# Ordering of GpSimd work around the per-head value spread in a raw Bass FFN–attention–FFN kernel

A Trainium2 kernel in raw Bass, reviewed for correctness before it was run.

## The reference

~~~python
import numpy as np
import jax
import jax.numpy as jnp
def _softmax(x, axis=-1):
    return jax.nn.softmax(x, axis=axis)
def _gelu(x):
    return jax.nn.gelu(x, approximate=True)
def _silu(x):
    return jax.nn.silu(x)
def _sigmoid(x):
    return jax.nn.sigmoid(x)
def _layernorm(x, axis=-1, eps=1e-05):
    m = jnp.mean(x, axis=axis, keepdims=True)
    v = jnp.var(x, axis=axis, keepdims=True)
    return (x - m) / jnp.sqrt(v + eps)
def _scatter_add(tgt, idx, src, axis=0):
    return tgt.at[idx].add(src)
def _segment_sum(src, seg, n):
    return jax.ops.segment_sum(src, seg, n)
kernel_name = 'mk_macaron_d1_jaxref_r8_5af665'
def setup_inputs(seed: int=0):
    np.random.seed(seed)
    _w = jnp.asarray
    def _L0_attn_setup():
        import jax, jax.numpy as jnp
        import numpy as np
        EMBED_DIM = 128
        NUM_HEADS = 16
        HEAD_DIM = EMBED_DIM // NUM_HEADS
        def _sinusoid_pos_emb(seq_len, dim):
            pos = jnp.arange(seq_len, dtype=jnp.float32)
            idx = jnp.arange(dim // 2, dtype=jnp.float32)
            inv_freq = 1.0 / 10000.0 ** (2.0 * idx / dim)
            ang = pos[:, None] * inv_freq[None, :]
            return jnp.concatenate([jnp.sin(ang), jnp.cos(ang)], axis=-1)
        def _relative_shift(x):
            b, h, s, _ = x.shape
            x = jnp.pad(x, ((0, 0), (0, 0), (0, 0), (1, 0)))
            x = x.reshape(b, h, s + 1, s)
            return x[:, :, 1:, :].reshape(b, h, s, s)
        key = jax.random.key(seed)
        ks = jax.random.split(key, 12)
        D = EMBED_DIM
        sc = 1.0 / np.sqrt(D)
        inp = {'x': jax.random.normal(ks[0], (2, 256, D), dtype=jnp.float32)}
        for i, name in enumerate(['Wq', 'Wk', 'Wv', 'Wp', 'Wo']):
            inp[name] = jax.random.normal(ks[1 + i], (D, D), dtype=jnp.float32) * sc
            inp['b' + name[1].lower()] = jnp.zeros((D,), dtype=jnp.float32)
        inp['u'] = jax.random.normal(ks[6], (1, NUM_HEADS, 1, HEAD_DIM), dtype=jnp.float32) * 0.05
        inp['v'] = jax.random.normal(ks[7], (1, NUM_HEADS, 1, HEAD_DIM), dtype=jnp.float32) * 0.05
        return inp
    _L0_attn_in = _L0_attn_setup()
    def _L0_ffn_setup():
        import jax, jax.numpy as jnp
        import numpy as np
        LN_EPS = 1e-05
        def layer_norm(x, g, b):
            mu = jnp.mean(x, axis=-1, keepdims=True)
            var = jnp.mean(jnp.square(x - mu), axis=-1, keepdims=True)
            return (x - mu) * jax.lax.rsqrt(var + LN_EPS) * g + b
        def ternary_quant(w):
            scale = 1.0 / jnp.clip(jnp.mean(jnp.abs(w)), 1e-05)
            wq = jnp.clip(jnp.round(w * scale), -1.0, 1.0) / scale
            return w + jax.lax.stop_gradient(wq - w)
        key = jax.random.key(seed)
        ks = jax.random.split(key, 3)
        dim, hidden = (128, 512)
        B, S = (8, 128)
        x = jax.random.normal(ks[0], (B, S, dim), dtype=jnp.float32)
        w1 = jax.random.normal(ks[1], (hidden, dim), dtype=jnp.float32) * 0.02
        w2 = jax.random.normal(ks[2], (dim, hidden), dtype=jnp.float32) * 0.02
        return {'x': x, 'ln1_g': jnp.ones((dim,), jnp.float32), 'ln1_b': jnp.zeros((dim,), jnp.float32), 'w1': w1, 'b1': jnp.zeros((hidden,), jnp.float32), 'ln2_g': jnp.ones((hidden,), jnp.float32), 'ln2_b': jnp.zeros((hidden,), jnp.float32), 'w2': w2, 'b2': jnp.zeros((dim,), jnp.float32)}
    _L0_ffn_in = _L0_ffn_setup()
    _d = {'L0_attn_x': _L0_attn_in['x'], 'L0_attn_Wq': _L0_attn_in['Wq'], 'L0_attn_bq': _L0_attn_in['bq'], 'L0_attn_Wk': _L0_attn_in['Wk'], 'L0_attn_bk': _L0_attn_in['bk'], 'L0_attn_Wv': _L0_attn_in['Wv'], 'L0_attn_bv': _L0_attn_in['bv'], 'L0_attn_Wp': _L0_attn_in['Wp'], 'L0_attn_bp': _L0_attn_in['bp'], 'L0_attn_Wo': _L0_attn_in['Wo'], 'L0_attn_bo': _L0_attn_in['bo'], 'L0_attn_u': _L0_attn_in['u'], 'L0_attn_v': _L0_attn_in['v'], 'L0_ffn_ln1_g': _L0_ffn_in['ln1_g'], 'L0_ffn_ln1_b': _L0_ffn_in['ln1_b'], 'L0_ffn_w1': _L0_ffn_in['w1'], 'L0_ffn_b1': _L0_ffn_in['b1'], 'L0_ffn_ln2_g': _L0_ffn_in['ln2_g'], 'L0_ffn_ln2_b': _L0_ffn_in['ln2_b'], 'L0_ffn_w2': _L0_ffn_in['w2'], 'L0_ffn_b2': _L0_ffn_in['b2']}
    _x0 = _d['L0_attn_x']
    _d['L0_attn_x'] = jax.random.normal(jax.random.fold_in(jax.random.key(seed), 1), (4, 512, 128), dtype=_x0.dtype)
    del _x0
    return _d
def reference(L0_attn_x, L0_attn_Wq, L0_attn_bq, L0_attn_Wk, L0_attn_bk, L0_attn_Wv, L0_attn_bv, L0_attn_Wp, L0_attn_bp, L0_attn_Wo, L0_attn_bo, L0_attn_u, L0_attn_v, L0_ffn_ln1_g, L0_ffn_ln1_b, L0_ffn_w1, L0_ffn_b1, L0_ffn_ln2_g, L0_ffn_ln2_b, L0_ffn_w2, L0_ffn_b2):
    def _L0_attn_ref(x, Wq, bq, Wk, bk, Wv, bv, Wp, bp, Wo, bo, u, v):
        import jax, jax.numpy as jnp
        import numpy as np
        EMBED_DIM = 128
        NUM_HEADS = 16
        HEAD_DIM = EMBED_DIM // NUM_HEADS
        def _sinusoid_pos_emb(seq_len, dim):
            pos = jnp.arange(seq_len, dtype=jnp.float32)
            idx = jnp.arange(dim // 2, dtype=jnp.float32)
            inv_freq = 1.0 / 10000.0 ** (2.0 * idx / dim)
            ang = pos[:, None] * inv_freq[None, :]
            return jnp.concatenate([jnp.sin(ang), jnp.cos(ang)], axis=-1)
        def _relative_shift(x):
            b, h, s, _ = x.shape
            x = jnp.pad(x, ((0, 0), (0, 0), (0, 0), (1, 0)))
            x = x.reshape(b, h, s + 1, s)
            return x[:, :, 1:, :].reshape(b, h, s, s)
        B, S, D = x.shape
        H, P = (NUM_HEADS, HEAD_DIM)
        def heads(t):
            return t.reshape(B, S, H, P).transpose(0, 2, 1, 3)
        q = heads(x @ Wq + bq)
        k = heads(x @ Wk + bk)
        val = heads(x @ Wv + bv)
        pos = _sinusoid_pos_emb(S, D) @ Wp + bp
        pos = pos.reshape(S, H, P).transpose(1, 0, 2)
        content_score = jnp.einsum('bhsp,bhtp->bhst', q + u, k)
        pos_score = jnp.einsum('bhsp,htp->bhst', q + v, pos)
        pos_score = _relative_shift(pos_score)
        score = (content_score + pos_score) / jnp.sqrt(jnp.float32(P))
        weights = jax.nn.softmax(score, axis=-1)
        out = jnp.einsum('bhst,bhtp->bhsp', weights, val)
        out = out.transpose(0, 2, 1, 3).reshape(B, S, D)
        return out @ Wo + bo
    def _L0_ffn_ref(x, ln1_g, ln1_b, w1, b1, ln2_g, ln2_b, w2, b2):
        import jax, jax.numpy as jnp
        import numpy as np
        LN_EPS = 1e-05
        def layer_norm(x, g, b):
            mu = jnp.mean(x, axis=-1, keepdims=True)
            var = jnp.mean(jnp.square(x - mu), axis=-1, keepdims=True)
            return (x - mu) * jax.lax.rsqrt(var + LN_EPS) * g + b
        def ternary_quant(w):
            scale = 1.0 / jnp.clip(jnp.mean(jnp.abs(w)), 1e-05)
            wq = jnp.clip(jnp.round(w * scale), -1.0, 1.0) / scale
            return w + jax.lax.stop_gradient(wq - w)
        h = layer_norm(x, ln1_g, ln1_b)
        h = jnp.einsum('bsd,hd->bsh', h, ternary_quant(w1)) + b1
        h = jax.nn.gelu(h, approximate=False)
        h = layer_norm(h, ln2_g, ln2_b)
        out = jnp.einsum('bsh,dh->bsd', h, ternary_quant(w2)) + b2
        return out
    x = L0_attn_x
    x = x + 0.5 * _L0_ffn_ref(_layernorm(x, axis=-1), L0_ffn_ln1_g, L0_ffn_ln1_b, L0_ffn_w1, L0_ffn_b1, L0_ffn_ln2_g, L0_ffn_ln2_b, L0_ffn_w2, L0_ffn_b2)
    x = x + _L0_attn_ref(_layernorm(x, axis=-1), L0_attn_Wq, L0_attn_bq, L0_attn_Wk, L0_attn_bk, L0_attn_Wv, L0_attn_bv, L0_attn_Wp, L0_attn_bp, L0_attn_Wo, L0_attn_bo, L0_attn_u, L0_attn_v)
    x = x + 0.5 * _L0_ffn_ref(_layernorm(x, axis=-1), L0_ffn_ln1_g, L0_ffn_ln1_b, L0_ffn_w1, L0_ffn_b1, L0_ffn_ln2_g, L0_ffn_ln2_b, L0_ffn_w2, L0_ffn_b2)
    return x
_drawn_inputs = setup_inputs
def setup_inputs(seed=0):
    import zlib
    import numpy as np
    out = dict(_drawn_inputs(seed))
    spreads = {'L0_attn_bq': (0.0, 0.717),
     'L0_attn_bk': (0.0, 0.8),
     'L0_attn_bv': (0.0, 0.1),
     'L0_attn_bp': (0.0, 0.8),
     'L0_attn_bo': (0.0, 0.1),
     'L0_ffn_ln1_g': (1.0, 0.2),
     'L0_ffn_ln1_b': (0.0, 0.275),
     'L0_ffn_b1': (0.0, 0.1),
     'L0_ffn_ln2_g': (1.0, 0.2),
     'L0_ffn_ln2_b': (0.0, 0.284),
     'L0_ffn_b2': (0.0, 0.1)}
    factors = {'L0_attn_u': 8.0, 'L0_attn_v': 8.0}
    for name, (base, spread) in spreads.items():
        noise = np.random.default_rng([zlib.crc32(name.encode()), seed]).standard_normal(out[name].shape)
        drawn = base * np.exp(spread * noise) if base else spread * noise
        out[name] = jnp.asarray(drawn.astype(out[name].dtype))
    for name, factor in factors.items():
        out[name] = (out[name] * factor).astype(out[name].dtype)
    return out
~~~

## The kernel before

This version failed with a data race:

~~~text
RaceCondition: Serialization hazard (Pool instruction with Q7 core 2 reading SBUF partitions 32-47 then Pool instruction with Q7 core 0 reading SBUF partitions 32-47): the earlier instruction is Pool instruction #93 and engine Pool is only synchronized with Pool instructions through #77 when the current instruction issues; two Q7 cores both reading, or both writing, the same 16 SBUF partitions at the same time can corrupt data and hang the Pool engine (seen on trn2 hardware). Make the Pool engine wait for the earlier instruction's completion before it issues the current one.
Earlier instruction:
I-602 :  PL TensorTensor out=[dt.float32@x_set+1920:[[2048, 128], [1, 128]]] in=[dt.float32@x_set+1920:[[2048, 128], [1, 128]], dt.float32@bo_row_set:[[128, 128], [1, 128]]] op=AluOpType.add  update:S[x_bo]++1
Current instruction:
I-606 :  PL TensorCopy out=[dt.float32@v_diag_set+131080:[[4096, 32], [32, 64], [1, 8]]] in=[dt.float32@v_rep_set+262144:[[8192, 32], [128, 64], [1, 8]]]  update:S[v_diag_ready]++1
~~~

~~~python
from contextlib import ExitStack
import numpy as np
import concourse.bass as bass
from concourse import mybir
F32 = mybir.dt.float32
F16 = mybir.dt.float16
U32 = mybir.dt.uint32
ALU = mybir.AluOpType
ACT = mybir.ActivationFunctionType
AX = mybir.AxisListType
B, S, D = 4, 512, 128
H, HP = 16, 8
HID = 512
NT = B * S // 128
HC = HID // 128
NI = 8
NQ = S // 4 // NI
NG = S // NI
KB = S // 32
EPS = 1e-5
SCALE = float(HP) ** -0.5
SB = 4
ZW = 2 * S - NI
ZB0 = S - NI + 2
LOADS = 16
def macaron_kernel(nc, ins, out):
    (x_d, wq_d, bq_d, wk_d, bk_d, wv_d, bv_d, wp_d, bp_d, wo_d, bo_d, u_d, v_d,
     g1_d, lb1_d, w1_d, b1_d, g2_d, lb2_d, w2_d, b2_d, embT_d, ident_d) = ins
    qs_dram = nc.dram_tensor("qs_scratch", (D, 2, 3, B * S), F16, kind="Internal").ap()
    qc_dram = nc.dram_tensor("qc_scratch", (D, 4, B * S), F16, kind="Internal").ap()
    kc_dram = nc.dram_tensor("kc_scratch", (D, 4, B, S), F16, kind="Internal").ap()
    z_dram = nc.dram_tensor("z_scratch", (D, 2, 3, 2 * S), F16, kind="Internal").ap()
    at_dram = nc.dram_tensor("attn_scratch", (H, HP, 16, 128), F32, kind="Internal").ap()
    with ExitStack() as ctx:
        def sb(name, shape, dt=F32):
            return ctx.enter_context(nc.sbuf_tensor(name, shape, dt))
        def sem(name):
            return ctx.enter_context(nc.semaphore(name))
        x = sb("x", [128, NT, D])
        xT = sb("xT", [128, B * S])
        xh = sb("xh", [128, 4, D])
        ident = sb("ident", [128, 128])
        ones = sb("ones", [128, 128])
        w1T = sb("w1T", [128, HID])
        w2T = sb("w2T", [128, HC, D])
        w2g = sb("w2g", [128, HC, D])
        b1row = sb("b1row", [128, HID])
        half_const = sb("half_const", [128, D])
        bo_row = sb("bo_row", [128, D])
        wo_sb = sb("wo_sb", [128, D])
        cols = sb("cols", [128, 32])
        minus_half = sb("minus_half", [128, 4])
        stat = sb("stat", [128, 2, 6])
        mv = sb("mv", [128, NT, 2])
        rs = sb("rs", [128, NT])
        gstat = sb("gstat", [128, 2, 6])
        gmv = sb("gmv", [128, NT, 2])
        grs = sb("grs", [128, NT])
        stage_q = sb("stage_q", [128, 2, 3, B * S], F16)
        stage_c = sb("stage_c", [128, 2, B * S], F16)
        stage_k = sb("stage_k", [128, 2, S], F16)
        stage_z = sb("stage_z", [128, 2, 3, ZW], F16)
        probs = sb("probs", [128, 4, S])
        negmax = sb("negmax", [128, 8])
        rowsum = sb("rowsum", [128, H * NQ])
        pT = sb("pT", [128, 2, NQ, S])
        v_rep = sb("v_rep", [128, B * KB, D])
        v_diag = sb("v_diag", [128, 2, B * KB, 4, HP])
        o_sb = sb("o_sb", [128, 2, 128])
        ps = [ctx.enter_context(nc.psum_tensor(f"ps{i}", [128, 512], F32)) for i in range(8)]
        pTf = pT[:, :, :, :].rearrange("p a q s -> p (a q s)")
        wq_sb, wk_sb, wv_sb, wp_sb = (pTf[:, 128 * n:128 * n + 128] for n in range(4))
        embT = pTf[:, 512:1024]
        bv_row = pTf[:, 1024:1152]
        qf = pTf[:, 2048:3072].rearrange("p (a n) -> p a n", a=2)
        kf = pTf[:, 3072:3584]
        pf = pTf[:, 3584:4096]
        half = pTf[:, 4096:4096 + 6 * 1024].bitcast(F16).rearrange("p (a n) -> p a n", a=6)
        uh, ul, vh, vl, kh, kl = (half[:, n, :] for n in range(6))
        zs = pTf[:, 10240:12288].bitcast(F16).rearrange("p (a n) -> p a n", a=4)
        v_sb = pTf[:, 12288:14336].rearrange("p (t n) -> p t n", t=NT)
        w1_sb = pTf[:, 14336:14848].rearrange("p (c n) -> p c n", c=HC)
        w2_sb = pTf[:, 14848:15360]
        tern = pTf[:, 15360:16384].rearrange("p (a n) -> p a n", a=2)
        tmp_t = pTf[:, 4096:5120].rearrange("p (a n) -> p a n", a=2)
        lb2_rep = pTf[:, 5120:5632].rearrange("p (c n) -> p c n", c=HC)
        b2_row = pTf[:, 5632:5760]
        vrf = v_rep[:, :, :].rearrange("p a n -> p (a n)")
        hs = vrf[:, 0:1024].rearrange("p (a n) -> p a n", a=2)
        ge = vrf[:, 1024:2560].rearrange("p (a n) -> p a n", a=3)
        gn = vrf[:, 2560:3584].rearrange("p (a n) -> p a n", a=2)
        gT = vrf[:, 3584:4608].rearrange("p (a n) -> p a n", a=2)
        attnT = pTf[:, 0:2048]
        rec = pTf[:, 2048:2304]
        recx = pTf[:, 4096:6144].rearrange("p (q h e) -> p q h e", q=NQ, h=H)
        g1c, lb1c, bqc, uc, vc, bkc, bpc = (cols[:, n:n + 1] for n in range(7))
        quc, qvc = cols[:, 7:8], cols[:, 8:9]
        g2c, lb2c = cols[:, 9:13], cols[:, 13:17]
        wsum, wclip, wscale, wstep = (cols[:, n:n + 2] for n in (17, 19, 21, 23))
        x_in = sem("x_in")
        weights_in = sem("weights_in")
        qkv_weights_in = sem("qkv_weights_in")
        ones_set = sem("ones_set")
        wsum_ready = sem("wsum_ready")
        wtotal_ready = sem("wtotal_ready")
        dve_step = sem("dve_step")
        tern_ready = sem("tern_ready")
        tern_turned = sem("tern_turned")
        w1_ready = sem("w1_ready")
        w2_ready = sem("w2_ready")
        lb2_ready = sem("lb2_ready")
        const_summed = sem("const_summed")
        const_ready = sem("const_ready")
        bias_cols_ready = sem("bias_cols_ready")
        stage_zero = sem("stage_zero")
        ln = [{n: sem(f"{n}{f}") for n in ("stat", "mean", "rstd0_", "rstd", "xhat", "turned", "xT")}
              for f in range(3)]
        ff = [{n: sem(f"{n}{f}") for n in ("hid", "hid_biased", "gelu", "gstat", "gmean", "gvar", "grstd",
                                          "gnorm", "gturned", "gT", "ffn", "x_const", "x_new")}
              for f in range(2)]
        pos_mm = sem("pos_mm")
        pos_f = sem("pos_f")
        pos_split = sem("pos_split")
        zs_zero = sem("zs_zero")
        q_mm = sem("q_mm")
        k_mm = sem("k_mm")
        v_mm = sem("v_mm")
        q_f = sem("q_f")
        k_f = sem("k_f")
        q_high = sem("q_high")
        q_split = sem("q_split")
        k_high = sem("k_high")
        k_split = sem("k_split")
        v_ready = sem("v_ready")
        v_rep_in = sem("v_rep_in")
        scratch_out = sem("scratch_out")
        staged = [sem("staged_even"), sem("staged_odd")]
        v_diag_ready = sem("v_diag_ready")
        v_diag_zero = sem("v_diag_zero")
        scores_ready = sem("scores_ready")
        max_ready = sem("max_ready")
        probs_ready = sem("probs_ready")
        pT_ready = sem("pT_ready")
        av_ready = sem("av_ready")
        o_ready = sem("o_ready")
        o_out = sem("o_out")
        attn_in = sem("attn_in")
        rec_ready = sem("rec_ready")
        recx_ready = sem("recx_ready")
        rec_turned = sem("rec_turned")
        attn_scaled = sem("attn_scaled")
        wo_mm = sem("wo_mm")
        x_bo = sem("x_bo")
        x_attn = sem("x_attn")
        out_done = sem("out_done")
        x_of = [x_in, ff[0]["x_new"], x_attn]
        def x_made(eng, f, t):
            eng.wait_ge(x_of[f], 16 * B if f == 0 else t + 1)
        block = ctx.enter_context(nc.Block())
        def row(ap, n):
            return bass.AP(ap.tensor, ap.offset, [[0, 128], [1, n]])
        def col(ap):
            return ap.rearrange("(p a) -> p a", a=1)
        @block.sync
        def _(sp):
            xv = x_d.rearrange("b (t p) d -> b p t d", p=128)
            for b in range(B):
                sp.dma_start(x[:, 4 * b:4 * b + 4, :], xv[b]).then_inc(x_in, 16)
            sp.wait_ge(pos_split, 2)
            for t, kind, src in ((0, 0, 0), (1, 0, 2), (0, 1, 0), (1, 1, 1), (0, 2, 2), (1, 2, 3)):
                sp.dma_start(z_dram[:, t, kind, :], zs[:, src, :]).then_inc(scratch_out, 16)
            for b in range(B):
                c = slice(b * S, (b + 1) * S)
                sp.wait_ge(q_split, b + 1)
                for t, src in ((0, uh), (1, uh), (2, ul), (3, ul)):
                    sp.dma_start(qc_dram[:, t, c], src[:, c]).then_inc(scratch_out, 16)
                for t, kind, src in ((0, 0, vl), (0, 1, vh), (1, 1, vh)):
                    sp.dma_start(qs_dram[:, t, kind, c], src[:, c]).then_inc(scratch_out, 16)
                n = (NI - 1) * NG
                for t, kind, src in ((1, 0, vl), (0, 2, vh), (1, 2, vh)):
                    sp.dma_start(qs_dram[:, t, kind, b * S:b * S + n],
                                 src[:, b * S + NG:(b + 1) * S]).then_inc(scratch_out, 16)
                    sp.dma_start(qs_dram[:, t, kind, b * S + n:(b + 1) * S],
                                 src[:, b * S + 1:b * S + 1 + NG]).then_inc(scratch_out, 16)
                sp.wait_ge(k_split, b + 1)
                for t, src in ((0, kh), (1, kl), (2, kh), (3, kl)):
                    sp.dma_start(kc_dram[:, t, b, :], src[:, c]).then_inc(scratch_out, 16)
            sp.wait_ge(ff[0]["x_new"], NT)
            sp.wait_ge(v_ready, NT)
            vr = v_rep[:, :, :].rearrange("p (t k) n -> p t k n", k=4)
            for quad in range(4):
                for kq in range(4):
                    sp.dma_start(vr[32 * quad:32 * quad + 32, :, kq, :],
                                 v_sb[32 * kq:32 * kq + 32, :, :]).then_inc(v_rep_in, 16)
            n_scratch = 6 + B * (4 + 3 + 6 + 4)
            sp.wait_ge(scratch_out, 16 * n_scratch)
            sp.wait_ge(stage_zero, 4)
            def stage(h, par):
                q_rows = qs_dram.rearrange("(h p) t k n -> h (p t) k n", p=HP)[h]
                c_rows = qc_dram.rearrange("(h p) t n -> h (p t) n", p=HP)[h]
                k_rows = kc_dram.rearrange("(h p) t b n -> h b (p t) n", p=HP)[h]
                z_rows = z_dram.rearrange("(h p) t k n -> h (p t) k n", p=HP)[h]
                done = staged[par]
                for ii in range(NI):
                    i = NI - 1 - ii
                    src = q_rows.rearrange("r k (b m) -> r (k b) m", b=B)[:, :, i * NG:(i + 1) * NG]
                    dst = stage_q[16 * ii:16 * ii + 16, par, :, :].rearrange(
                        "r k (b m) -> r (k b) m", b=B)[:, :, i * NG:(i + 1) * NG]
                    sp.dma_start(dst, src).then_inc(done, 16)
                for b in range(B):
                    sp.dma_start(stage_c[32 * b:32 * b + 32, par, b * S:(b + 1) * S],
                                 c_rows[:, b * S:(b + 1) * S]).then_inc(done, 16)
                sp.dma_start(stage_k[:, par, :], k_rows).then_inc(done, 16)
                for kind, lo, hi in ((0, 0, ZW), (1, 0, S), (2, ZB0, ZW)):
                    zr = z_rows[:, kind, :]
                    src = bass.AP(zr.tensor, zr.offset + lo, [[1, NI]] + [list(zr.ap[0])] + [[1, hi - lo]])
                    sp.dma_start(stage_z[:, par, kind, lo:hi], src).then_inc(done, 16)
            stage(0, 0)
            stage(1, 1)
            sp.wait_ge(scores_ready, NQ)
            stage(2, 0)
            def send_o(h, par):
                sp.wait_ge(o_ready, h + 1)
                sp.dma_start(at_dram[h].rearrange("p j n -> j p n"),
                             o_sb[:, par, :]).then_inc(o_out, 16)
            with sp.Fori(0, (H - 4) // 2) as it:
                for k in range(2):
                    par = (3 + k) % 2
                    sp.wait_ge(scores_ready, (it * 2 + (2 + k)) * NQ)
                    stage(it * 2 + (3 + k), par)
                    send_o(it * 2 + k, k)
            sp.wait_ge(scores_ready, (H - 2) * NQ)
            stage(H - 1, 1)
            for h in range(H - 4, H):
                send_o(h, h % 2)
            sp.wait_ge(o_out, 16 * H)
            sp.dma_start(attnT, at_dram.rearrange("h p j n -> (h p) (j n)")).then_inc(attn_in, 16)
            ov = out.rearrange("b (t p) d -> (b t) p d", p=128)
            for t in range(NT):
                sp.wait_ge(ff[1]["x_new"], t + 1)
                sp.dma_start(ov[t], x[:, t, :]).then_inc(out_done, 16)
            sp.wait_ge(out_done, 16 * NT)
        @block.gpsimd
        def _(pool):
            nc.gpsimd.memset(ones[:, :], 1.0).then_inc(ones_set, 1)
            nc.gpsimd.memset(minus_half[:, :], -0.5).then_inc(ones_set, 1)
            pool.wait_ge(ones_set, 2)
            nc.gpsimd.memset(zs[:, :, :], 0.0).then_inc(zs_zero, 1)
            def ln_rstd(f):
                s = ln[f]
                for g in range(B):
                    var, r = mv[:, 4 * g:4 * g + 4, 1], rs[:, 4 * g:4 * g + 4]
                    pool.wait_ge(s["mean"], 4 * g + 4)
                    m, a = (1.0, EPS) if f == 1 else (1 + EPS, EPS * EPS)
                    nc.gpsimd.tensor_scalar(r, var, m, a, ALU.mult, ALU.add).then_inc(s["rstd0_"], 1)
                    pool.wait_ge(s["rstd0_"], g + 1)
                    nc.gpsimd.tensor_tensor(r, r, minus_half[:, :], ALU.pow).then_inc(s["rstd"], 1)
            def ffn_small(f):
                s = ff[f]
                for t in range(NT):
                    if t % 4 == 0:
                        pool.wait_ge(ln[2 * f]["xhat"], t + 4)
                    if t == 0 and f == 0:
                        pool.wait_ge(const_ready, 1)
                    nc.gpsimd.tensor_tensor(x[:, t, :], x[:, t, :], half_const[:, :], ALU.add)\
                        .then_inc(s["x_const"], 1)
                    pool.wait_ge(s["gmean"], t + 1)
                    r = grs[:, t:t + 1]
                    nc.gpsimd.tensor_scalar(r, gmv[:, t, 1:2], 1.0, EPS, ALU.mult, ALU.add)\
                        .then_inc(s["gvar"], 1)
                    pool.wait_ge(s["gvar"], t + 1)
                    nc.gpsimd.tensor_tensor(r, r, minus_half[:, 0:1], ALU.pow).then_inc(s["grstd"], 1)
            ln_rstd(0)
            for par in range(2):
                nc.gpsimd.memset(stage_q[:, par, :, :].bitcast(U32), 0).then_inc(stage_zero, 1)
                nc.gpsimd.memset(stage_c[:, par, :].bitcast(U32), 0).then_inc(stage_zero, 1)
            nc.gpsimd.memset(v_diag[:, :, :, :, :], 0.0).then_inc(v_diag_zero, 1)
            ffn_small(0)
            ln_rstd(1)
            for t in range(NT):
                if t % 4 == 0:
                    pool.wait_ge(ln[1]["xhat"], t + 4)
                nc.gpsimd.tensor_tensor(x[:, t, :], x[:, t, :], bo_row[:, :], ALU.add).then_inc(x_bo, 1)
            def spread_v(h, par):
                for quad in range(4):
                    q = slice(32 * quad, 32 * quad + 32)
                    nc.gpsimd.tensor_copy(v_diag[q, par, :, quad, :],
                                          v_rep[q, :, bass.ds(h * HP, HP)]).then_inc(v_diag_ready, 1)
            pool.wait_ge(v_diag_zero, 1)
            pool.wait_ge(v_rep_in, 16 * 16)
            spread_v(0, 0)
            spread_v(1, 1)
            with pool.Fori(0, (H - 2) // 2) as it:
                for k in range(2):
                    pool.wait_ge(av_ready, it * 2 + (k + 1))
                    spread_v(it * 2 + (2 + k), k)
            ln_rstd(2)
            ffn_small(1)
        @block.scalar
        def _(act):
            loads = [(w1_sb, w1_d.rearrange("(c p) d -> p c d", p=128)), (w2_sb, w2_d),
                     (ident[:, :], ident_d), (g1c, col(g1_d)), (lb1c, col(lb1_d)),
                     (b1row[:, :], row(b1_d, HID)), (b2_row, row(b2_d, D)), (bo_row[:, :], row(bo_d, D))]
            for c in range(HC):
                for dst, src in ((g2c, g2_d), (lb2c, lb2_d)):
                    loads.append((dst[:, c:c + 1], col(src[c * 128:(c + 1) * 128])))
            for dst, src in loads:
                act.dma_start(dst, src).then_inc(weights_in, 16)
            loads = ((wp_sb, wp_d), (embT, embT_d), (wq_sb, wq_d), (wk_sb, wk_d), (wv_sb, wv_d),
                     (wo_sb[:, :], wo_d), (bv_row, row(bv_d, D)), (bqc, col(bq_d)), (bkc, col(bk_d)),
                     (bpc, col(bp_d)), (uc, u_d.rearrange("a h b p -> (a b h p)").rearrange("(p a) -> p a", a=1)),
                     (vc, v_d.rearrange("a h b p -> (a b h p)").rearrange("(p a) -> p a", a=1)))
            for dst, src in loads:
                act.dma_start(dst, src).then_inc(qkv_weights_in, 16)
            act.wait_ge(weights_in, 16 * 16)
            act.wait_ge(ones_set, 1)
            for c in range(HC):
                nc.scalar.activation(lb2_rep[:, c, :], ones[:, :], ACT.Copy, scale=lb2c[:, c:c + 1])\
                    .then_inc(lb2_ready, 1)
            act.wait_ge(tern_turned, 1)
            nc.scalar.activation(w1T[:, :], ps[0][:, :], ACT.Copy, scale=wstep[:, 0:1]).then_inc(w1_ready, 1)
            def ln_evac(f):
                s = ln[f]
                for g in range(B):
                    act.wait_ge(s["turned"], 4 * g + 4)
                    dst, src = xT[:, g * 512:(g + 1) * 512], ps[6 + g % 2][:, :]
                    if f == 1:
                        nc.scalar.activation(dst, src, ACT.Copy).then_inc(s["xT"], 1)
                    else:
                        nc.scalar.activation(dst, src, ACT.Identity, scale=g1c, bias=lb1c).then_inc(s["xT"], 1)
            def ffn(f):
                s = ff[f]
                for n in range(NT + 3):
                    if n < NT:
                        act.wait_ge(s["hid_biased"], n + 1)
                        if n >= 3:
                            act.wait_ge(s["gnorm"], n - 2)
                        nc.scalar.activation(ge[:, n % 3, :], hs[:, n % 2, :], ACT.Gelu).then_inc(s["gelu"], 1)
                    t = n - 3
                    if t >= 0:
                        act.wait_ge(s["gturned"], t + 1)
                        if t >= 2:
                            act.wait_ge(s["ffn"], t - 1)
                        nc.scalar.activation(gT[:, t % 2, :], ps[2 + t % 2][:, :], ACT.Copy).then_inc(s["gT"], 1)
            ln_evac(0)
            act.wait_ge(qkv_weights_in, 16 * 12)
            act.wait_ge(pos_mm, 1)
            nc.scalar.activation(pf, ps[5][:, :], ACT.Identity, bias=bpc).then_inc(pos_f, 1)
            ffn(0)
            ln_evac(1)
            for b in range(B):
                act.wait_ge(q_mm, b + 1)
                act.wait_ge(bias_cols_ready, 2)
                if b:
                    act.wait_ge(q_split, b)
                    act.wait_ge(k_split, b)
                nc.scalar.activation(qf[:, 0, :], ps[0][:, :], ACT.Identity, scale=SCALE, bias=quc).then_inc(q_f, 1)
                nc.scalar.activation(qf[:, 1, :], ps[0][:, :], ACT.Identity, scale=SCALE, bias=qvc).then_inc(q_f, 1)
                act.wait_ge(k_mm, b + 1)
                nc.scalar.activation(kf, ps[1][:, :], ACT.Identity, bias=bkc).then_inc(k_f, 1)
            def exp_tile(h, q):
                act.wait_ge(max_ready, h * NQ + (q + 1))
                if not (isinstance(h, int) and h * NQ + q < 4):
                    act.wait_ge(pT_ready, h * NQ + (q - 3))
                nc.scalar.activation(probs[:, q % 4, :], ps[q % SB][:, :], ACT.Exp,
                                     bias=negmax[:, q % 8:q % 8 + 1],
                                     accum_out=rowsum[:, bass.ds(h * NQ + q, 1)]).then_inc(probs_ready, 1)
            def take_o(h, par):
                act.wait_ge(av_ready, h + 1)
                if not (isinstance(h, int) and h < 2):
                    act.wait_ge(o_out, (h - 1) * 16)
                nc.scalar.activation(o_sb[:, par, :], ps[4 + par][:, 0:128], ACT.Copy).then_inc(o_ready, 1)
            for h in range(2):
                for q in range(NQ):
                    exp_tile(h, q)
            for h in range(2, 4):
                for q in range(NQ):
                    exp_tile(h, q)
                    if q == 3:
                        take_o(h - 2, h % 2)
            with act.Fori(0, (H - 4) // 2) as it:
                for k in range(2):
                    for q in range(NQ):
                        exp_tile(it * 2 + (4 + k), q)
                        if q == 3:
                            take_o(it * 2 + (2 + k), k)
            for h in (H - 2, H - 1):
                take_o(h, h % 2)
            ln_evac(2)
            ffn(1)
        @block.vector
        def _(dve):
            steps = [0]
            def chain(ins):
                ins.then_inc(dve_step, 1)
                steps[0] += 1
                dve.wait_ge(dve_step, steps[0])
            def ln_stat(f, t):
                s = ln[f]
                x_made(dve, f, t)
                nc.vector.bn_stats(stat[:, t % 2, :], x[:, t, :]).then_inc(s["stat"], 1)
                dve.wait_ge(s["stat"], t + 1)
                nc.vector.bn_aggr(mv[:, t, :], stat[:, t % 2, :]).then_inc(s["mean"], 1)
            def ln_xhat(f, t):
                s = ln[f]
                dve.wait_ge(s["rstd"], t // 4 + 1)
                if t >= 4:
                    dve.wait_ge(s["turned"], t - 3)
                nc.vector.tensor_scalar(xh[:, t % 4, :], x[:, t, :], mv[:, t, 0:1], rs[:, t:t + 1],
                                        ALU.subtract, ALU.mult).then_inc(s["xhat"], 1)
            for t in range(NT):
                ln_stat(0, t)
            dve.wait_ge(weights_in, 16 * 16)
            nc.vector.tensor_reduce(wsum[:, 0:1], w1_sb, AX.XY, ALU.add,
                                    apply_absolute_value=True)
            nc.vector.tensor_reduce(wsum[:, 1:2], w2_sb, AX.X, ALU.add,
                                    apply_absolute_value=True).then_inc(wsum_ready, 1)
            dve.wait_ge(wtotal_ready, 1)
            chain(nc.vector.tensor_scalar(wclip, ps[4][:, 0:2], 1.0 / (D * HID), 1e-5, ALU.mult, ALU.max))
            chain(nc.vector.reciprocal(wscale, wclip))
            chain(nc.vector.reciprocal(wstep, wscale))
            for n, w in enumerate((w1_sb.rearrange("p c n -> p (c n)"), w2_sb)):
                sc = wscale[:, n:n + 1]
                nc.vector.tensor_scalar(tmp_t[:, 0, :], w, sc, 0.5, ALU.mult, ALU.is_gt)
                chain(nc.vector.tensor_scalar(tmp_t[:, 1, :], w, sc, -0.5, ALU.mult, ALU.is_lt))
                nc.vector.tensor_tensor(tern[:, n, :], tmp_t[:, 0, :], tmp_t[:, 1, :], ALU.subtract)\
                    .then_inc(tern_ready, 1)
                dve.wait_ge(tern_ready, n + 1)
            for t in range(NT):
                ln_xhat(0, t)
            dve.wait_ge(tern_turned, 2)
            for c in range(HC):
                nc.vector.tensor_scalar(w2T[:, c, :], ps[1][:, c * 128:(c + 1) * 128], wstep[:, 1:2], None,
                                        ALU.mult)
                ins = nc.vector.tensor_scalar(w2g[:, c, :], ps[1][:, c * 128:(c + 1) * 128], wstep[:, 1:2],
                                              g2c[:, c:c + 1], ALU.mult, ALU.mult)
            ins.then_inc(w2_ready, 1)
            dve.wait_ge(const_summed, 1)
            chain(nc.vector.tensor_tensor(half_const[:, :], ps[4][:, 0:128], b2_row, ALU.add))
            nc.vector.tensor_scalar(half_const[:, :], half_const[:, :], 0.5, None, ALU.mult)\
                .then_inc(const_ready, 1)
            dve.wait_ge(qkv_weights_in, 16 * 12)
            for dst, src in ((quc, uc), (qvc, vc)):
                chain(nc.vector.tensor_tensor(dst, bqc, src, ALU.add))
                nc.vector.tensor_scalar(dst, dst, SCALE, None, ALU.mult).then_inc(bias_cols_ready, 1)
            dve.wait_ge(pos_f, 1)
            dve.wait_ge(zs_zero, 1)
            chain(nc.vector.tensor_copy(zs[:, 0, 0:S], pf))
            nc.vector.tensor_copy(zs[:, 2, S + 1:2 * S], zs[:, 0, 0:S - 1]).then_inc(pos_split, 1)
            chain(nc.vector.tensor_tensor(zs[:, 1, 0:S], pf, zs[:, 0, 0:S], ALU.subtract))
            nc.vector.tensor_copy(zs[:, 3, S + 1:2 * S], zs[:, 1, 0:S - 1]).then_inc(pos_split, 1)
            def ffn(f, between=lambda t: None):
                s = ff[f]
                for n in range(NT + 6):
                    if n < NT:
                        dve.wait_ge(s["hid"], n + 1)
                        if n >= 2:
                            dve.wait_ge(s["gelu"], n - 1)
                        nc.vector.tensor_tensor(hs[:, n % 2, :], ps[n % 2][:, :], b1row[:, :], ALU.add)\
                            .then_inc(s["hid_biased"], 1)
                    t = n - 1
                    if 0 <= t < NT:
                        dve.wait_ge(s["gelu"], t + 1)
                        nc.vector.bn_stats(gstat[:, t % 2, :], ge[:, t % 3, :]).then_inc(s["gstat"], 1)
                    t = n - 4
                    if 0 <= t < NT:
                        dve.wait_ge(s["ffn"], t + 1)
                        dve.wait_ge(s["x_const"], t + 1)
                        nc.vector.scalar_tensor_tensor(x[:, t, :], ps[4 + t % 2][:, 0:128], 0.5, x[:, t, :],
                                                       ALU.mult, ALU.add).then_inc(s["x_new"], 1)
                    t = n - 1
                    if 0 <= t < NT:
                        dve.wait_ge(s["gstat"], t + 1)
                        nc.vector.bn_aggr(gmv[:, t, :], gstat[:, t % 2, :]).then_inc(s["gmean"], 1)
                    t = n - 2
                    if 0 <= t < NT:
                        dve.wait_ge(s["grstd"], t + 1)
                        if t >= 2:
                            dve.wait_ge(s["gturned"], t - 1)
                        nc.vector.tensor_scalar(gn[:, t % 2, :], ge[:, t % 3, :], gmv[:, t, 0:1],
                                                grs[:, t:t + 1], ALU.subtract, ALU.mult).then_inc(s["gnorm"], 1)
                    if 0 <= n - 5 < NT:
                        between(n - 5)
            ffn(0, lambda t: ln_stat(1, t))
            for t in range(NT):
                ln_xhat(1, t)
            tok = lambda ap: ap.rearrange("p (g i) -> p i g", i=NI)
            for b in range(B):
                c = slice(b * S, (b + 1) * S)
                for n, (hi, lo) in enumerate(((uh, ul), (vh, vl))):
                    dst = lambda a: a[:, c].rearrange("p (i g) -> p i g", i=NI)
                    dve.wait_ge(q_f, 2 * b + n + 1)
                    nc.vector.tensor_copy(dst(hi), tok(qf[:, n, :])).then_inc(q_high, 1)
                    dve.wait_ge(q_high, 2 * b + n + 1)
                    ins = nc.vector.tensor_tensor(dst(lo), tok(qf[:, n, :]), dst(hi), ALU.subtract)
                ins.then_inc(q_split, 1)
                dve.wait_ge(k_f, b + 1)
                nc.vector.tensor_copy(kh[:, c], kf).then_inc(k_high, 1)
                dve.wait_ge(k_high, b + 1)
                nc.vector.tensor_tensor(kl[:, c], kf, kh[:, c], ALU.subtract).then_inc(k_split, 1)
                for t in range(4 * b, 4 * b + 4):
                    dve.wait_ge(v_mm, t + 1)
                    nc.vector.tensor_tensor(v_sb[:, t, :], ps[2 + t % 2][:, 0:128], bv_row, ALU.add)\
                        .then_inc(v_ready, 1)
            dve.wait_ge(scratch_out, 16 * (6 + B * 17))
            dve.wait_ge(v_rep_in, 16 * 16)
            def row_max(h, q):
                dve.wait_ge(scores_ready, h * NQ + (q + 1))
                nc.vector.tensor_reduce(negmax[:, q % 8:q % 8 + 1], ps[q % SB][:, :], AX.X, ALU.max,
                                        negate=True).then_inc(max_ready, 1)
            def turn(h, par, q):
                dve.wait_ge(probs_ready, h * NQ + (q + 1))
                if q == 0 and not (isinstance(h, int) and h < 2):
                    dve.wait_ge(av_ready, h - 1)
                nc.vector.transpose(pT[:, par, q, :], probs[:, q % 4, :]).then_inc(pT_ready, 1)
            def head(h, par, first=False):
                for q in range(NQ):
                    row_max(h, q)
                    if q >= 2:
                        turn(h, par, q - 2)
                    elif not first:
                        turn(h - 1, 1 - par, NQ - 2 + q)
            head(0, 0, True)
            head(1, 1)
            with dve.Fori(0, (H - 2) // 2) as it:
                for k in range(2):
                    head(it * 2 + (2 + k), k)
            turn(H - 1, 1, NQ - 2)
            turn(H - 1, 1, NQ - 1)
            dve.wait_ge(probs_ready, H * NQ)
            dve.wait_ge(av_ready, H)
            nc.vector.reciprocal(rec, rowsum[:, :]).then_inc(rec_ready, 1)
            dve.wait_ge(rec_ready, 1)
            src = rec.rearrange("p (h q) -> p q h", q=NQ)
            for e in range(HP):
                ins = nc.vector.tensor_copy(recx[:, :, :, e], src)
            ins.then_inc(recx_ready, 1)
            dve.wait_ge(attn_in, 16)
            av = attnT.rearrange("p (b j q i) -> p q j b i", b=B, j=4, q=NQ)
            for q in range(NQ):
                dve.wait_ge(rec_turned, q // 4 + 1)
                r = ps[q // 4][:, (q % 4) * 128:(q % 4 + 1) * 128].rearrange("p (j b i) -> p j b i", j=4, b=B)
                ins = nc.vector.tensor_tensor(av[:, q], av[:, q], r, ALU.mult)
            ins.then_inc(attn_scaled, 1)
            for t in range(NT):
                dve.wait_ge(wo_mm, t + 1)
                dve.wait_ge(x_bo, t + 1)
                nc.vector.tensor_tensor(x[:, t, :], x[:, t, :], ps[4 + t % 2][:, 0:128], ALU.add)\
                    .then_inc(x_attn, 1)
                ln_stat(2, t)
            for t in range(NT):
                ln_xhat(2, t)
            ffn(1)
        @block.tensor
        def _(pe):
            mm = nc.tensor.matmul
            pe.wait_ge(ones_set, 1)
            pe.wait_ge(wsum_ready, 1)
            mm(ps[4][:, 0:2], ones[:, :], wsum, start=True, stop=True).then_inc(wtotal_ready, 1)
            pe.wait_ge(weights_in, 16 * 16)
            for n in range(2):
                pe.wait_ge(tern_ready, n + 1)
                for c in range(HC):
                    ins = nc.tensor.transpose(ps[n][:, c * 128:(c + 1) * 128],
                                              tern[:, n, c * 128:(c + 1) * 128], ident[:, :])
                ins.then_inc(tern_turned, 1)
            def ln_turn(f):
                s = ln[f]
                for t in range(NT):
                    g = t // 4
                    pe.wait_ge(s["xhat"], t + 1)
                    if g >= 2:
                        pe.wait_ge(s["xT"], g - 1)
                    nc.tensor.transpose(ps[6 + g % 2][:, (t % 4) * 128:(t % 4 + 1) * 128], xh[:, t % 4, :],
                                        ident[:, :]).then_inc(s["turned"], 1)
            def ffn(f):
                s = ff[f]
                for n in range(NT + 4):
                    if n < NT:
                        pe.wait_ge(ln[2 * f]["xT"], n // 4 + 1)
                        if n >= 2:
                            pe.wait_ge(s["hid_biased"], n - 1)
                        mm(ps[n % 2][:, :], xT[:, n * 128:(n + 1) * 128], w1T[:, :],
                           start=True, stop=True).then_inc(s["hid"], 1)
                    t = n - 3
                    if 0 <= t < NT:
                        pe.wait_ge(s["gnorm"], t + 1)
                        if t >= 2:
                            pe.wait_ge(s["gT"], t - 1)
                        for c in range(HC):
                            ins = nc.tensor.transpose(ps[2 + t % 2][:, c * 128:(c + 1) * 128],
                                                      gn[:, t % 2, c * 128:(c + 1) * 128], ident[:, :])
                        ins.then_inc(s["gturned"], 1)
                    t = n - 4
                    if 0 <= t < NT:
                        pe.wait_ge(s["gT"], t + 1)
                        if t >= 2:
                            pe.wait_ge(s["x_new"], t - 1)
                        for c in range(HC):
                            ins = mm(ps[4 + t % 2][:, 0:128], gT[:, t % 2, c * 128:(c + 1) * 128],
                                     w2g[:, c, :], start=(c == 0), stop=(c == HC - 1))
                        ins.then_inc(s["ffn"], 1)
            ln_turn(0)
            pe.wait_ge(w2_ready, 1)
            pe.wait_ge(lb2_ready, HC)
            for c in range(HC):
                ins = mm(ps[4][:, 0:128], lb2_rep[:, c, :], w2T[:, c, :], start=(c == 0), stop=(c == HC - 1))
            ins.then_inc(const_summed, 1)
            pe.wait_ge(qkv_weights_in, 16 * 12)
            mm(ps[5][:, :], wp_sb, embT, start=True, stop=True).then_inc(pos_mm, 1)
            pe.wait_ge(w1_ready, 1)
            pe.wait_ge(const_ready, 1)
            pe.wait_ge(pos_f, 1)
            ffn(0)
            ln_turn(1)
            pe.wait_ge(ff[0]["x_new"], NT)
            for b in range(B):
                pe.wait_ge(ln[1]["xT"], b + 1)
                c = slice(b * S, (b + 1) * S)
                if b:
                    pe.wait_ge(q_f, 2 * b)
                    pe.wait_ge(k_f, b)
                mm(ps[0][:, :], wq_sb, xT[:, c], start=True, stop=True).then_inc(q_mm, 1)
                mm(ps[1][:, :], wk_sb, xT[:, c], start=True, stop=True).then_inc(k_mm, 1)
                for t in range(4 * b, 4 * b + 4):
                    if t >= 2:
                        pe.wait_ge(v_ready, t - 1)
                    mm(ps[2 + t % 2][:, 0:128], xT[:, t * 128:(t + 1) * 128], wv_sb,
                       start=True, stop=True).then_inc(v_mm, 1)
            pe.wait_ge(v_ready, NT)
            pe.wait_ge(q_f, 2 * B)
            pe.wait_ge(k_f, B)
            def scores(h, par, q):
                if not (isinstance(h, int) and h * NQ + q < SB):
                    pe.wait_ge(probs_ready, h * NQ + (q + 1 - SB))
                bank = ps[q % SB]
                def rows(a, j):
                    return a.rearrange("k (b g) -> k b g", g=NG)[:, :, j * NQ + q]
                for j in range(4):
                    o = bank[32 * j:32 * j + 32, :]
                    mm(o, rows(stage_c[:, par, :], j), stage_k[:, par, :], start=True, stop=False,
                       skip_group_check=True)
                for j in range(4):
                    a0 = 128 * j + NI * q
                    o = bank[32 * j:32 * j + 32, :]
                    m0 = S - NI - a0
                    mm(o, rows(stage_q[:, par, 0, :], j), stage_z[:, par, 0, m0:m0 + S], start=False,
                       stop=False, skip_group_check=True)
                for j in range(4):
                    a0 = 128 * j + NI * q
                    n = a0 + NI
                    m0 = S - NI - a0
                    mm(bank[32 * j:32 * j + 32, 0:n], rows(stage_q[:, par, 1, :], j),
                       stage_z[:, par, 1, m0:m0 + n], start=False, stop=False, skip_group_check=True)
                for j in range(4):
                    a0 = 128 * j + NI * q
                    m0 = S - NI - a0
                    ins = mm(bank[32 * j:32 * j + 32, a0 + 2:S], rows(stage_q[:, par, 2, :], j),
                             stage_z[:, par, 2, m0 + a0 + 2:m0 + S], start=False, stop=True,
                             skip_group_check=True)
                ins.then_inc(scores_ready, 1)
            def values(h, par, kb):
                if kb == 0:
                    pe.wait_ge(pT_ready, (h + 1) * NQ)
                    pe.wait_ge(v_diag_ready, (h + 1) * 4)
                    if not (isinstance(h, int) and h < 2):
                        pe.wait_ge(o_ready, h - 1)
                for b in range(B):
                    mov = pT[:, par, :, 32 * kb + NI * b:32 * kb + NI * (b + 1)]
                    ins = mm(ps[4 + par][32 * b:32 * b + 32, 0:128],
                             v_diag[:, par, b * KB + kb, :, :].rearrange("p j e -> p (j e)"), mov,
                             start=(kb == 0), stop=(kb == KB - 1), skip_group_check=True)
                if kb == KB - 1:
                    ins.then_inc(av_ready, 1)
            def head(h, par, staged_count, first=False):
                pe.wait_ge(staged[par], staged_count)
                for q in range(NQ):
                    scores(h, par, q)
                    if not first and q >= 3:
                        values(h - 1, 1 - par, q - 3)
                if not first:
                    for kb in range(NQ - 3, KB):
                        values(h - 1, 1 - par, kb)
            head(0, 0, 16 * LOADS, True)
            head(1, 1, 16 * LOADS)
            head(2, 0, 2 * 16 * LOADS)
            with pe.Fori(0, (H - 4) // 2) as it:
                for k in range(2):
                    head(it * 2 + (3 + k), 1 - k, (it + (2 + k)) * (16 * LOADS))
            head(H - 1, 1, (H // 2) * 16 * LOADS)
            for kb in range(KB):
                values(H - 1, 1, kb)
            pe.wait_ge(recx_ready, 1)
            for q in range(NQ):
                ins = mm(ps[q // 4][:, (q % 4) * 128:(q % 4 + 1) * 128],
                         recx[:, q, :, :].rearrange("p h e -> p (h e)"), ident[:, :], start=True, stop=True)
                if q % 4 == 3:
                    ins.then_inc(rec_turned, 1)
            pe.wait_ge(attn_scaled, 1)
            pe.wait_ge(o_ready, H)
            for t in range(NT):
                if t >= 2:
                    pe.wait_ge(x_attn, t - 1)
                mm(ps[4 + t % 2][:, 0:128], attnT[:, t * 128:(t + 1) * 128], wo_sb[:, :],
                   start=True, stop=True).then_inc(wo_mm, 1)
            ln_turn(2)
            pe.wait_ge(x_attn, NT)
            ffn(1)
_INS = ["x", "Wq", "bq", "Wk", "bk", "Wv", "bv", "Wp", "bp", "Wo", "bo", "u", "v"]
_FFN = ["ln1_g", "ln1_b", "w1", "b1", "ln2_g", "ln2_b", "w2", "b2"]
def kernel(**inputs):
    import concourse.bacc as bacc
    from concourse.bass_utils import run_bass_kernel_spmd
    pos = np.arange(S, dtype=np.float32)
    idx = np.arange(D // 2, dtype=np.float32)
    inv_freq = (np.float32(1.0) / np.float32(10000.0) ** (np.float32(2.0) * idx / np.float32(D))).astype(np.float32)
    ang = pos[:, None] * inv_freq[None, :]
    emb = np.concatenate([np.sin(ang), np.cos(ang)], axis=-1).astype(np.float32)
    nc = bacc.Bacc("TRN2", target_bir_lowering=False, num_devices=1)
    arrays, args = {}, []
    named = [(n, inputs["L0_attn_" + n]) for n in _INS] + [(n, inputs["L0_ffn_" + n]) for n in _FFN]
    named += [("embT", emb.T), ("ident", np.eye(128, dtype=np.float32))]
    for name, a in named:
        a = np.ascontiguousarray(a)
        arrays[f"in_{name}"] = a
        args.append(nc.dram_tensor(f"in_{name}", a.shape, mybir.dt.from_np(a.dtype), kind="ExternalInput").ap())
    out = nc.dram_tensor("out_0", (B, S, D), F32, kind="ExternalOutput").ap()
    macaron_kernel(nc, args, out)
    r = run_bass_kernel_spmd(nc, [arrays], core_ids=[0])
    return r.results[0]["out_0"]
~~~

## The change

The per-head copies that spread V into the block-diagonal `v_diag` run on 32-partition slices, while the GpSimd adds before them run on all 128 partitions, so different Q7 cores touch the same partitions. The change makes GpSimd wait for all `x_bo` adds before the first slice copy. Each later copy waits for the one before it through `v_diag_ready`, and the last copy must finish before the closing layer norm begins. The arithmetic and data layout stay as they were.

~~~diff
--- before.py
+++ after.py
@@ -283,8 +283,12 @@
                 nc.gpsimd.tensor_tensor(x[:, t, :], x[:, t, :], bo_row[:, :], ALU.add).then_inc(x_bo, 1)
             def spread_v(h, par):
                 for quad in range(4):
                     q = slice(32 * quad, 32 * quad + 32)
+                    if isinstance(h, int) and h * 4 + quad == 0:
+                        pool.wait_ge(x_bo, NT)
+                    else:
+                        pool.wait_ge(v_diag_ready, h * 4 + quad)
                     nc.gpsimd.tensor_copy(v_diag[q, par, :, quad, :],
                                           v_rep[q, :, bass.ds(h * HP, HP)]).then_inc(v_diag_ready, 1)
             pool.wait_ge(v_diag_zero, 1)
             pool.wait_ge(v_rep_in, 16 * 16)
@@ -293,8 +297,9 @@
             with pool.Fori(0, (H - 2) // 2) as it:
                 for k in range(2):
                     pool.wait_ge(av_ready, it * 2 + (k + 1))
                     spread_v(it * 2 + (2 + k), k)
+            pool.wait_ge(v_diag_ready, 4 * H)
             ln_rstd(2)
             ffn_small(1)
         @block.scalar
         def _(act):
~~~

## The check

The check is the build for the chip, then a run in the instruction-level simulator with its race detector on. The run must end, and the outputs must be finite and agree with the reference within bounds. The ways it can end:

A. it passes
B. a data race: two accesses to the same memory (SBUF, PSUM or DRAM) that nothing orders, a PSUM bank conflict among them
C. a semaphore race: a wait that different increments can meet, or an increment or clear that is not ordered with a wait and can change what the wait sees
D. deadlock or hang: instructions wait on each other for ever, whether the build finds the cycle, the simulator stops, or the run times out
E. NaN or inf turns up in an output or on the way
F. wrong values: finite, but they differ from the reference by more than the check allows
G. a read of memory that was never written or still holds another tile's data, or an access out of bounds
H. the build refuses the kernel: no space, an operand or instruction that the hardware rules do not allow, or a check of the builder such as low-precision accumulation
I. the chip stops the program with an error

## The review, before the run

**Reported hazard.** Pool #93 is the last `x_bo` add (t = 15, all partitions, core 2 on 32-47). The quad 1 copy has core 0 on 32-47. Pool was synchronised only through #77, which fits the last `ln_rstd(1)` op. `pool.wait_ge(x_bo, NT)` needs 16, and the loop gives 16 increments, so it covers the last add. The Trainium skill's "GPSIMD Engine Reference" says consecutive Pool instructions are no barrier between Q7 cores, and that a wait on the completion semaphore is the remedy.

**Counts on `v_diag_ready`.** Copy (h, quad) waits for `h * 4 + quad`, exactly the number of earlier copies.
- h = 0 waits on `x_bo`, then 1, 2, 3. h = 1 waits 4..7.
- The loop runs 7 trips of 2, so h = 2..15 and the waits are 8..63.
- The total is 64, met by `pool.wait_ge(v_diag_ready, 4 * H)` before the full-partition `ln_rstd(2)`.
- In the loop `h` is not an int, so the else branch is taken. Similar register expressions already appear in other waits.

**Deadlock.** Each new wait is on an earlier Pool instruction.
- `spread_v(h)` needs `av_ready >= h-1`.
- `values(h-1)` starts after `scores(h, 3)`. The `turn(h-1, 15)` it needs follows `row_max(h, 1)`, so no cycle forms.
- `take_o(h)` needs `send_o(h-2)`, which SP issues after `scores_ready >= h*NQ`.

**Attention buffers.**
- Score banks: `scores` waits `probs_ready` for the tile four back, whose `exp_tile` follows its `row_max`.
- `probs` slots wait `pT_ready` idx-3. `negmax` has eight slots and is protected through the score-bank chain.
- `stage(h)` waits `(h-1)*NQ` scores. There are 8+4+1+3 = 16 loads, and the parity semaphores count 256 per stage; head 15 waits 8*256.
- `ps[4+par]` is reused only after `o_ready >= h-1`.
- pT aliases: DVE waits for all 74 `scratch_out` DMAs and all 16 `v_rep_in` DMAs before the first `turn`. `rec`, `recx` and `attnT` come after `av_ready` or `o_out` is complete.
- `ffn(1)` overwrites `v_rep` through `hs`. PE waited for `v_diag_ready` 64 before `wo_mm`, which orders it after the copies.

**Layout and numerics.**
- m = S-1-a+c gives P[S-1-a+c] for c <= a, zero at c = a+1, and P[c-a-2] beyond, matching the relative shift.
- `stage_z` stagger ii = 7-i reproduces m. Its largest read is index 2S-1.
- Score matmuls open with `start=True` per 32-partition quadrant; the rest accumulate.
- The double layer norm uses v(1+eps)+eps², which is exact algebra. The fp16 splits drop only the low-low position term.
- `recx` with the identity gives rows (h e) and columns (j b i), matching `av`.

**Least trusted: `o_out`.** `act.wait_ge(o_out, (h - 1) * 16)` is meant to say that `send_o(h-2)` has finished reading `o_sb`. `send_o(h-1)` needs only `o_ready >= h`, so it can be issued before that wait, and SP does not wait for one send before the next.
- At h = 2 the threshold is 16, the amount that `send_o(0)` and `send_o(1)` each add.
- The Trainium skill's "DMA: Bandwidth & Descriptors" warns about in-flight DMAs sharing one semaphore; `staged` is split by parity for this reason, `o_out` is not.
- The sends are about one head of 16 tiles apart and each moves 64 KiB. The earlier one should land long before the later one is issued, so wrong data is unlikely in simulation. A strict detector could still object, and the earlier failure stopped before this code was exercised.

Other DMA semaphores are waited on at their full totals, or, for `staged`, with the next batch held back. The named hazard is closed with exact counts and no second data race was found.

A 61%, B 8%, C 17%, D 3%, E 1%, F 6%, G 2%, H 1%, I 1%.

Forecast: A.

## The result

The version failed with a semaphore race.

~~~text
SemaphoreRace: Activation (I-1524) waits for semaphore $189 o_out >= 208, which can be met by SP (I-413) (incremented it to 208) and also by SP (I-415) (incremented it to 224): on hardware the wait may pass after either.
~~~

## The repair

A later version passed the same check. Against the failing version:

~~~diff
--- before.py
+++ after.py
@@ -143,7 +143,7 @@
         pT_ready = sem("pT_ready")
         av_ready = sem("av_ready")
         o_ready = sem("o_ready")
-        o_out = sem("o_out")
+        o_out = [sem("o_out_even"), sem("o_out_odd")]
         attn_in = sem("attn_in")
         rec_ready = sem("rec_ready")
         recx_ready = sem("recx_ready")
@@ -222,7 +222,7 @@
             def send_o(h, par):
                 sp.wait_ge(o_ready, h + 1)
                 sp.dma_start(at_dram[h].rearrange("p j n -> j p n"),
-                             o_sb[:, par, :]).then_inc(o_out, 16)
+                             o_sb[:, par, :]).then_inc(o_out[par], 16)
             with sp.Fori(0, (H - 4) // 2) as it:
                 for k in range(2):
                     par = (3 + k) % 2
@@ -233,7 +233,8 @@
             stage(H - 1, 1)
             for h in range(H - 4, H):
                 send_o(h, h % 2)
-            sp.wait_ge(o_out, 16 * H)
+            for par in range(2):
+                sp.wait_ge(o_out[par], 16 * (H // 2))
             sp.dma_start(attnT, at_dram.rearrange("h p j n -> (h p) (j n)")).then_inc(attn_in, 16)
             ov = out.rearrange("b (t p) d -> (b t) p d", p=128)
             for t in range(NT):
@@ -370,10 +371,10 @@
                 nc.scalar.activation(probs[:, q % 4, :], ps[q % SB][:, :], ACT.Exp,
                                      bias=negmax[:, q % 8:q % 8 + 1],
                                      accum_out=rowsum[:, bass.ds(h * NQ + q, 1)]).then_inc(probs_ready, 1)
-            def take_o(h, par):
+            def take_o(h, par, pair):
                 act.wait_ge(av_ready, h + 1)
                 if not (isinstance(h, int) and h < 2):
-                    act.wait_ge(o_out, (h - 1) * 16)
+                    act.wait_ge(o_out[par], pair * 16)
                 nc.scalar.activation(o_sb[:, par, :], ps[4 + par][:, 0:128], ACT.Copy).then_inc(o_ready, 1)
             for h in range(2):
                 for q in range(NQ):
@@ -382,15 +383,15 @@
                 for q in range(NQ):
                     exp_tile(h, q)
                     if q == 3:
-                        take_o(h - 2, h % 2)
+                        take_o(h - 2, h % 2, 0)
             with act.Fori(0, (H - 4) // 2) as it:
                 for k in range(2):
                     for q in range(NQ):
                         exp_tile(it * 2 + (4 + k), q)
                         if q == 3:
-                            take_o(it * 2 + (2 + k), k)
+                            take_o(it * 2 + (2 + k), k, it + 1)
             for h in (H - 2, H - 1):
-                take_o(h, h % 2)
+                take_o(h, h % 2, H // 2 - 1)
             ln_evac(2)
             ffn(1)
         @block.vector
~~~

## Why

**The fault.** ScalarE must not refill a slot of `o_sb` until SP's DMA out of that slot has finished. The guard is one counter shared by both slots:

`act.wait_ge(o_out, (h - 1) * 16)`

Every send, of either parity, adds 16 through `o_sb[:, par, :]).then_inc(o_out, 16)`.

**The arithmetic.** Threshold 208 is 13 * 16, so `h - 1` is 13 and the waiter is `take_o` for h = 14, the first call in `for h in (H - 2, H - 1):`. Sends run in order h = 0 to 15. The thirteenth, h = 12, brings the counter to 208, and the fourteenth, h = 13, brings it to 224. Both come from SP's unrolled tail `for h in range(H - 4, H):`. The wait intends h = 12, because h = 14 reuses slot 0.

**Why either can meet it.** SP issues send 13 after `sp.wait_ge(o_ready, h + 1)`, that is `o_ready` 14, which the copy in `take_o(13)` supplies. That copy precedes the wait of `take_o(14)` in ScalarE's program. SP does not wait for send 12 to finish before issuing send 13. The previous ScalarE wait on `o_out`, for h = 13, asks for 192, which covers sends 0 to 11 by count. Sends 12 and 13 can therefore both be in flight. If early engine completions of send 13 filled the count, the counter could stand at 208 while send 12 was still reading slot 0. The copy for h = 14 would then overwrite that slot.

**What the repair does.** These lines remove the fault:
- `o_out = [sem("o_out_even"), sem("o_out_odd")]`
- `.then_inc(o_out[par], 16)`
- `act.wait_ge(o_out[par], pair * 16)` with its new `pair` arguments

For h = 14 the wait becomes the even counter at 7 * 16 = 112. The seventh even send is h = 12. The next even increment is send 14, which needs `o_ready` 15. Only the copy behind this very wait supplies that. One increment alone can now meet the threshold.

In the loop, `it + 1` gives the same alignment: at it = 0, h = 2 waits for 16 on the even counter, which is send 0. Each counter has at most one send outstanding at a wait. The order is real, so this is a cure and not a way of quieting the check.

Splitting the final wait into two waits of `16 * (H // 2)` follows from the two counters. The old wait at `16 * H` was a full total and was sound.

**What is unrelated.** The lines of the change under review (`pool.wait_ge(x_bo, NT)`, the waits on `v_diag_ready`) touch neither `o_out` nor `o_sb`. The `o_out` lines were already in the earlier version, whose run ended with the Pool hazard. The repair leaves the Pool waits alone and passes, so they do clear that hazard.

**Not settled.** By the code, the waits for h = 2 to 13 inside the loop ask for `(h - 1) * 16` too, yet the message names h = 14. Those waits use loop registers and h = 14 has a constant threshold. Whether that is why they were not named is not shown. The message also does not show that the wait actually passed early in the simulator.

## On a chip

Yes, it could do harm: the Trainium skill's page "DMA: Bandwidth & Descriptors" says that completion is not first-in first-out and that two in-flight DMAs sharing a semaphore can meet a wait early, with stale data observed on trn2 in one test program. Here the wait could pass early and the copy would overwrite an `o_sb` slot still being sent. By the code the two sends are about one head of work apart, so it would probably be rare; no chip run is shown.

## The review in hindsight

The review found the cause and still forecast A, with C at 17%. Under "Least trusted" it quoted `act.wait_ge(o_out, (h - 1) * 16)`, said that `send_o(h-1)` can be issued before that wait, and noted that `o_out` lacks the parity split that `staged` has.

The step that went wrong was to let this sentence settle the forecast: "The earlier one should land long before the later one is issued, so wrong data is unlikely in simulation." That is an estimate of time. It bears on wrong values, letter F, but a check with a race detector asks whether any wait orders the two increments. The review had already shown that none does.

Applying its own h = 2 example to the constant threshold at h = 14 would have given 208 against 224, the pair in the message. Its remark that the earlier failure stopped before this code was exercised was sound and counted towards C: those lines had not yet been cleared by any run.

The run contradicted no other conclusion, though the largest `stage_z` read is index 2S-2, not 2S-1 as the review says. The Pool waits were counted correctly, and that hazard did not return.

## What to carry to other kernels

For each wait on a DMA semaphore below its final total, find the next increment of that semaphore and ask whether it can be issued before the wait passes. If it can, and neither its issuer nor the waiting engine is ordered after the earlier DMA's completion, the wait may be met by the wrong DMA, however far apart the two usually run. With two buffer slots, give each slot its own semaphore, and check that the next increment of it depends on the waiter itself. When a run stopped at an earlier fault, treat the code after that point as unchecked.
